# A change to a kernel

A Trainium2 kernel in raw Bass. Each change is traced through the code before it is run; then its result is given, and at the end why.

## The inputs

From the reference program:

~~~python
kernel_name = 'mk_cond_resid_d4_seqx_r4_20ee24'
~~~

The reference program's inputs, by name, type and shape:

~~~text
x: float32 [4, 512, 512]
cond_2048: float32 [4, 512]
L0_cond_W_emb: float32 [512, 1024]
L0_cond_b_emb: float32 [1024]
L0_cond_g_norm: float32 [512]
L0_cond_W_qkv: float32 [512, 1536]
L0_cond_g_q: float32 [32]
L0_cond_g_k: float32 [32]
L0_cond_W_out: float32 [512, 512]
L1_cond_W_ih: float32 [512, 1536]
L1_cond_W_hh: float32 [512, 1536]
L1_cond_b_ih: float32 [1536]
L1_cond_b_hh: float32 [1536]
L3_cond_b: float32 [512]
~~~

## The kernel

This version passes the check below. Parts that the changes do not touch are left out, as marked.

~~~python
import math
import concourse.bass as bass
from concourse import mybir
from contextlib import ExitStack
F32 = mybir.dt.float32
BF16 = mybir.dt.bfloat16
ALU = mybir.AluOpType
ACT = mybir.ActivationFunctionType
AX = mybir.AxisListType
B, T, D, HEADS = 4, 512, 512, 16
P = 128
C = D // P
NG = 4
DH = D // HEADS
TAPS = B
PAD = TAPS - 1
TP = T + PAD
TB = T // P
NI = C * B
EPS = 1e-6
NS = C * B
R_COND, R_GN, R_B3, R_BES, R_BEH, R_BN, R_GQ, R_GK, NR = 0, 4, 5, 6, 7, 8, 9, 10, 11
def build(nc, x, vec, w_emb, w_qk, w_v, w_out, w_rz, w_n, w_hh, b_rz, out):
    with ExitStack() as ctx:
        def sb(name, shape, dt=F32):
            return ctx.enter_context(nc.sbuf_tensor(name, shape, dt))
        def sem(name):
            return ctx.enter_context(nc.semaphore(name))
        ps = ctx.enter_context(nc.psum_tensor("ps", [P, 8 * 512], F32))
        bank = [ps[:, 512 * i:512 * i + 512] for i in range(8)]
        whh = sb("whh", [P, C, 3 * D])
        seq = sb("seq", [P, NI, TP])
        vecT = sb("vecT", [P, C, NR])
        ident = sb("ident", [P, P])
        arena = sb("arena", [P, 36608])
        def at(first, n):
            return arena[:, first:first + n]
        used = [0]
        def take(n):
            used[0] += n
            return at(used[0] - n, n)
# ... lines 42 to 55 left out
        NPT = 3
# ... lines 57 to 75 left out
        seq_cb = seq[:].rearrange("p (c b) t -> p c b t", c=C)
        s_apart = sem("s_apart")
        s_whh, s_wih, s_brz = sem("s_whh"), sem("s_wih"), sem("s_brz")
        PQ, PK, SS, OB = 4, 5, 6, 7
# ... lines 80 to 92 left out
        wrz = at(0, 8 * D).rearrange("p (k n) -> p k n", k=C)
        wn = at(8 * D, 4 * D).rearrange("p (k n) -> p k n", k=C)
        n_early = at(8192, C * 3 * P).rearrange("p (c b t) -> p c b t", c=C, b=3)
        gi_n = at(9728, NI * (T + 1)).rearrange("p (i t) -> p i t", i=NI)
        bias_rz = at(18432, 2 * D)
        bias_hh = at(19456, 2 * D)
        stg = (at(20992, 2 * D), at(22016, 2 * D), at(20992, 2 * D), at(6144, 2 * D))
        SLOT, RING, HALF = 384, 16, 8
        ring = at(19456, RING * SLOT).rearrange("p (s n) -> p s n", s=RING)
        gi_d = nc.dram_tensor("gi_d", (B, T, 2 * NG, P), F32).ap()
        s_wn, g_bias, g_sum, g_clear, s_bhn = sem("s_wn"), sem("g_bias"), sem("g_sum"), sem("g_clear"), sem("s_bhn")
        g_unit, g_take, g_last, g_n = sem("g_unit"), sem("g_take"), sem("g_last"), sem("g_n")
        g_store = [sem(f"g_store{b}") for b in range(B)]
        s_ring = [sem("s_ring0"), sem("s_ring1")]
        UNIT = (("n", 0), ("n", 1), (0, 0), (0, 1), ("n", 2), (1, 0), (1, 1), ("n", 3), (2, 0), (2, 1))
        FINAL = (PQ, PK, 0, 1)
        def broadcast(v):
            return v.rearrange("(a n) -> a n", a=1).broadcast_to([P, v.shape[0]])
        def gate_of(c):
            return gi_n.rearrange("p (h b c) t -> p h c b t", h=2, c=2)[:, c // 2, c % 2]
        def load_ring(e, half, first):
            slots = slice(HALF * half, HALF * half + HALF)
            for g in range(NG):
                e.dma_start(ring[32 * g:32 * g + B, slots, 0:2 * P],
                            gi_d[:, first:first + HALF, 2 * g:2 * g + 2, :].rearrange("b t q n -> b t (q n)")
                            ).then_inc(s_ring[half], 16)
        def has_v(n):
            return n < 0 or (n % 4 >= 2 and n // 4 + 1 < B)
        def has_out(n):
            return n >= 4 and n % 4 < 2
        def v_of(n, i):
            return n // 4 + 1, 2 * (n % 2) + i
        def out_of(n, i):
            return n // 4 - 1, 2 * (n % 2) + i
        def has_x(n):
            return n in (1, 5, 9)
        with nc.Block() as block:
            @block.sync
            def _(e):
                e.dma_start(vecT[:].rearrange("p c r -> p (c r)"), vec).then_inc(l_vec, 16)
                e.dma_start(seq_cb[:, :, 0, PAD:TP], x[:, :, 0, :]).then_inc(l_x[0], 16)
                for c in range(2):
                    e.dma_start(wqk[:, c].rearrange("p s k n -> p (s k n)"), w_qk[:, c, :]).then_inc(l_qk[c], 16)
                e.dma_start(wv.rearrange("p k n -> p (k n)"), w_v).then_inc(l_v, 16)
                for c in range(2, C):
                    e.dma_start(wqk[:, c].rearrange("p s k n -> p (s k n)"), w_qk[:, c, :]).then_inc(l_qk[c], 16)
                e.dma_start(seq_cb[:, :, 1, PAD:TP], x[:, :, 1, :]).then_inc(l_x[1], 16)
                e.dma_start(wout.rearrange("p k n -> p (k n)"), w_out).then_inc(l_out, 16)
                for b in range(2, B):
                    e.dma_start(seq_cb[:, :, b, PAD:TP], x[:, :, b, :]).then_inc(l_x[b], 16)
                e.dma_start(whh[:].rearrange("p k n -> p (k n)"), w_hh).then_inc(s_whh, 16)
                e.wait_ge(p_v, TB * B)
                e.dma_start(w_all[:, 8 * D:12 * D], w_n).then_inc(s_wn, 16)
                for s in range(2):
                    e.wait_ge(p_proj[s], NS)
                e.dma_start(w_all[:, 0:8 * D], w_rz).then_inc(s_wih, 16)
                for s in range(2):
                    e.wait_ge(d_n[s], NS)
                e.dma_start(bias_rz, broadcast(b_rz[0:2 * D])).then_inc(g_bias, 16)
                e.dma_start(bias_hh, broadcast(b_rz[2 * D:4 * D])).then_inc(g_bias, 16)
                for b in range(B):
                    if b + 1 < B:
                        e.wait_ge(g_take, UNIT.index((b, 1)) + 1)
                    else:
                        e.wait_ge(g_clear, 1)
                        for g in range(NG):
                            v = b_rz[4 * D + P * g:4 * D + P * g + P]
                            e.dma_start(ring[32 * g:32 * g + B, :, 2 * P:SLOT],
                                        v.rearrange("(a s n) -> a s n", a=1, s=1).broadcast_to([B, RING, P])).then_inc(s_bhn, 16)
                        e.wait_ge(g_take, len(UNIT) + 2)
                    e.dma_start(gi_d[b, 0:P].rearrange("t j n -> t (j n)"), stg[b]).then_inc(g_store[b], 16)
                for b in range(B):
                    e.wait_ge(g_store[b], 16)
                for half in range(2):
                    load_ring(e, half, HALF * half)
                e.wait_ge(s_bhn, NG * 16)
                e.wait_ge(s_whh, 16)
            @block.gpsimd
            def _(e):
                def wait(sem_, n):
                    e.wait_ge(sem_, n)
                    e.sem_inc(s_apart, 1)
                def add_shift(b):
                    for c in range(C):
                        wait(d_xn, C * b + c + 1)
                        e.tensor_scalar(xnT[:, c], xnT[:, c], modT[:, 1, c, b:b + 1], 0.0, ALU.add, ALU.add
                                        ).then_inc(g_xn, 1)
                def add_first(n):
                    wait(a_exp, 8 * n + 4)
                    if n:
                        wait(p_sum, n)
                    e.tensor_tensor(acc, pT[:, (4 * n) % NPT], pT[:, (4 * n + 1) % NPT], ALU.add).then_inc(g_acc, 1)
                def add_third(n):
                    wait(g_acc, 2 * n + 1)
                    wait(a_exp, 8 * n + 6)
                    e.tensor_tensor(acc, acc, pT[:, (4 * n + 2) % NPT], ALU.add).then_inc(g_acc, 1)
                e.memset(ident[:], 0.0).then_inc(g_const, 1)
                wait(g_const, 1)
                e.affine_select(out=ident[:], in_=ident[:], compare_op=ALU.not_equal, fill=1.0, base=0,
                                pattern=[[-1, P]], channel_multiplier=1).then_inc(g_const, 1)
                e.memset(seq[:, :, 0:PAD], 0.0).then_inc(g_const, 1)
                for n in range(NS):
                    add_first(n)
                    if has_x(n):
                        add_shift(n // 4 + 1)
                    add_third(n)
            @block.scalar
            def _(e):
                def squares_x(b):
                    e.wait_ge(l_x[b], 16)
                    if b:
                        e.wait_ge(p_xs, C * b)
                    for c in range(C):
                        e.activation(xsq[:, c], seq_cb[:, c, b, PAD:TP], ACT.Square).then_inc(a_xsq, 1)
                def rms_x(b):
                    e.wait_ge(p_xs, C * b + C)
# ... lines 209 to 212 left out
                    e.activation(rxb, rxb, ACT.Exp, scale=-0.5).then_inc(a_rx, 1)
                def keep(s, n):
                    e.wait_ge(p_proj[s], n + 1)
                    if n:
                        e.wait_ge(d_n[s], n)
                    e.activation(raw[:, s], bank[PQ + s], ACT.Copy).then_inc(a_raw[s], 1)
                    if n:
                        e.wait_ge(p_norm[s], n)
                    e.activation(sqb[:, s], bank[PQ + s], ACT.Square).then_inc(a_sq[s], 1)
                def rms(s, n):
                    e.wait_ge(p_norm[s], n + 1)
                    e.activation(rnb[:, s], bank[SS], ACT.Ln, bias=eps[:], scale=1.0 / DH).then_inc(a_ln[s], 1)
                    e.wait_ge(a_ln[s], n + 1)
                    e.activation(rnb[:, s], rnb[:, s], ACT.Exp, scale=-0.5).then_inc(a_rn[s], 1)
                def values(n, i):
                    b, t = v_of(n, i)
                    e.wait_ge(p_v, TB * b + t + 1)
                    if b >= 2:
                        e.wait_ge(p_pv, 4 * C * (b - 1))
                    e.activation(v_nat[:, b % 2, t], bank[PQ + i], ACT.Copy).then_inc(a_v, 1)
                def tops(n):
                    e.wait_ge(p_top, n + 1)
                    e.activation(mT[:], bank[SS], ACT.Copy).then_inc(a_top, 1)
# ... lines 236 to 310 left out
            def _(e):
                def scale_x(b):
                    e.wait_ge(a_rx, 2 * b + 2)
                    if b:
                        for s in range(2):
                            e.wait_ge(p_proj[s], C * b)
                        e.wait_ge(p_v, TB * b)
                    for c in range(C):
                        e.scalar_tensor_tensor(xnT[:, c], seq_cb[:, c, b, PAD:TP], modT[:, 0, c, b:b + 1], rxb,
# ... lines 320 to 327 left out
                def maxima(n, j):
                    e.wait_ge(p_s, 4 * n + j + 1)
                    for h in range(2):
                        e.tensor_reduce(top[:, n % 2, NG * j + 2 * h:NG * j + 2 * h + 2],
                                        ps[:, 1024 * h:1024 * h + 1024].rearrange("p (g n) -> p g n", g=2),
                                        AX.X, ALU.max).then_inc(d_max, 1)
                def split(n):
# ... lines 335 to 337 left out
                    if n:
                        e.wait_ge(p_top, n)
                    e.tensor_scalar(th[:, :, :, 0], m, -1.0, None, ALU.mult).then_inc(d_hi, 1)
                    e.wait_ge(d_hi, n + 1)
                    e.scalar_tensor_tensor(th[:, :, :, 1], m, -1.0, th[:, :, :, 0], ALU.mult, ALU.subtract
                                           ).then_inc(d_top, 1)
                def heads_out(n):
                    b, c = divmod(n, C)
                    e.wait_ge(a_rsum, n + 1)
                    if b >= 2:
                        e.wait_ge(p_out, C * (b - 1))
                    e.tensor_tensor(oT[:, b % 2, c], bank[OB], rsum, ALU.mult).then_inc(d_o, 1)
                def add_out(n, i):
                    b, c = out_of(n, i)
                    e.wait_ge(p_out, C * b + c + 1)
                    e.tensor_tensor(seq_cb[:, c, b, PAD:TP], seq_cb[:, c, b, PAD:TP], bank[PQ + i], ALU.add
                                    ).then_inc(d_out, 1)
                def take(u):
                    e.wait_ge(g_unit, u + 1)
                    b, q = UNIT[u]
                    if b == "n":
                        e.tensor_copy(n_early[:, q].rearrange("p b t -> p (b t)"), bank[PQ + u % 2][:, 0:3 * P]
                                      ).then_inc(g_take, 1)
                    else:
                        if b == 2 and q == 0:
                            e.wait_ge(g_store[0], 16)
                        part = slice(D * q, D * q + D)
                        e.tensor_tensor(stg[b][:, part], bank[PQ + u % 2], bias_rz[:, part], ALU.add).then_inc(g_take, 1)
                def sum_biases():
                    e.wait_ge(g_bias, 32)
                    e.tensor_tensor(bias_rz, bias_rz, bias_hh, ALU.add).then_inc(g_sum, 1)
                    e.wait_ge(g_sum, 1)
                k = d_const
# ... lines 371 to 382 left out
                e.wait_ge(l_vec, 16)
                e.tensor_scalar(gqs[:], vecT[:, 0, R_GQ:R_GQ + 1], float(DH) ** -0.5, None, ALU.mult).then_inc(k, 1)
                e.wait_ge(p_emb, 1)
                e.transpose(sT[:], bank[PQ][:, 0:256].rearrange("p (q c i) -> p q c i", q=2, c=C)).then_inc(d_turn, 1)
# ... lines 387 to 391 left out
                e.scalar_tensor_tensor(modT[:, 0], modT[:, 0], 1.0, vecT[:, :, R_GN:R_GN + 1].broadcast_to([P, C, B]),
                                       ALU.add, ALU.mult).then_inc(d_mod, 1)
                e.wait_ge(d_mod, 3)
                scale_x(0)
# ... lines 396 to 405 left out
                for c in range(C):
                    d = wout[:, c, P * c:P * c + P]
                    e.tensor_tensor(d, d, ident[:], ALU.add).then_inc(d_wout, 1)
                for s in range(2):
                    for c in range(C):
# ... lines 411 to 438 left out
                    if has_out(n):
                        add_out(n, 0)
                for u in range(3, len(UNIT)):
                    take(u)
                heads_out(NS - 1)
                for b in range(B - 1):
                    e.wait_ge(g_store[b], 16)
                e.wait_ge(d_o, NS)
                e.memset(ring.rearrange("p s n -> p (s n)"), 0.0).then_inc(g_clear, 1)
                for c in range(C):
                    e.wait_ge(p_out, C * (B - 1) + c + 1)
                    e.tensor_tensor(seq_cb[:, c, B - 1, PAD:TP], seq_cb[:, c, B - 1, PAD:TP], bank[FINAL[c]], ALU.add
                                    ).then_inc(d_out, 1)
                for q in range(2):
                    part = slice(D * q, D * q + D)
                    e.wait_ge(g_last, q + 1)
                    e.tensor_tensor(stg[B - 1][:, part], bank[2 + q], bias_rz[:, part], ALU.add).then_inc(g_take, 1)
                e.wait_ge(p_pv, 4 * NS)
                e.memset(gi_n[:, :, T], 0.0)
            @block.tensor
            def _(e):
                def product(dst, w, v, start, stop):
                    for g in range(NG):
                        rows = slice(32 * g, 32 * g + 32)
                        last = e.matmul(dst[rows], w[:, rows], v, start=start, stop=stop)
                    return last
# ... lines 465 to 472 left out
                def project(s, n, chunks):
                    b, c = divmod(n, C)
                    for k in chunks:
# ... lines 476 to 487 left out
                        if k == C - 1:
                            last.then_inc(p_proj[s], 1)
                def free(e, m, i, n):
                    if m >= -2 and has_v(m):
                        b, t = v_of(m, i)
                        e.wait_ge(a_v, TB * b + t + 1)
                    elif has_out(m):
                        b, c = out_of(m, i)
# ... lines 496 to 541 left out
                def tile_x(n, i, chunks):
                    if has_v(n):
                        value_tile(n, i, chunks)
                    elif has_out(n):
                        out_tile(n, i, chunks)
# ... lines 547 to 752 left out
        used[0] = 33840
        def tile(shape):
            v = take(math.prod(shape[1:]))
            if len(shape) == 2:
                return v
            if len(shape) == 3:
                return v.rearrange("p (a b) -> p a b", a=shape[1])
            return v.rearrange("p (a b c) -> p a b c", a=shape[1], b=shape[2])
        BW = 104
        RZ_AT = [min(BW * j, 2 * D - BW) for j in range(-(-2 * D // BW))]
        N_AT = [P + min(BW * j, T - P - BW) for j in range(-(-(T - P) // BW))]
        BLOCKS = []
        for i in range(TB - 1):
            BLOCKS += [("rz", i + 1, b, first) for b in range(B) for first in RZ_AT]
            for first in (N_AT[0:2], N_AT[2:3], N_AT[3:4])[i]:
                BLOCKS += [("n", first, c, b) for c in range(C) for b in range(B)]
        NBLOCKS = len(BLOCKS)
        N_RZ = [sum(x[0] == "rz" for x in BLOCKS[:q]) for q in range(NBLOCKS + 1)]
        NH = NI // 2
        HS = 3 * NH
        hb = tile([P, 2, 2, HS + 1])
        trn = tile([P, 2, 2, P])
        trz = tile([P, 2, 64])
        r_d0 = tile([P, 2, 2 * NH])
        pre = tile([P, 2, 2 * NH])
        z_d0 = tile([P, 2, HS])
        zero = tile([P, P])
        prd = tile([P, 2, TAPS * NI * 2])
        blk = tile([P, 2, BW])
        fixed = tile([P, C, P])
        moving = tile([P, C, BW])
        st = {n: sem(n) for n in ("s_clear", "s_open", "s_h", "s_rn", "s_z", "s_tr", "s_sig", "s_pre",
                                  "s_tanh", "s_seed_rn", "s_seed_z", "s_x3", "s_pool", "s_part", "s_taken")}
        s_kept = [sem("s_kept0"), sem("s_kept1")]
        s_pair = [sem("s_pair0"), sem("s_pair1")]
        RN, RZ, FB = (0, 1), (2, 3), 4
        N_CLEAR = 9
        def h_of(u, h):
            return hb[:, u, h, 0:HS].rearrange("p (i s) -> p i s", s=3)[:, :, 2]
        POOL_OPS = 9
        s_store = sem("out_store")
        stores = [(P * i, P) for i in range(TB - 1)] + [(T - P, 64), (T - 64, 32), (T - 32, 32)]
        def store(e, first, n):
            e.wait_ge(st["s_pool"], POOL_OPS * ((first + n) // 2))
            e.dma_start(out[:, :, first:first + n], seq[:, :, first:first + n]).then_inc(s_store, 16)
        with nc.Block() as block:
            @block.sync
            def _(e):
                def bring_pair(q, v):
                    kind, a, b, c = BLOCKS[q]
                    ks = slice(2 * v, 2 * v + 2)
                    if kind == "rz":
                        held, held_before = (a, b), BLOCKS[q - 1][1:3] if q else None
                        weights, src = seq_cb[:, ks, b, PAD + P * a:PAD + P * a + P], wrz[:, ks, c:c + BW]
                    else:
                        held, held_before = (a, b), BLOCKS[q - 1][1:3]
                        weights, src = wn[:, ks, P * b:P * b + P], seq_cb[:, ks, c, PAD + a:PAD + a + BW]
                    if held == held_before:
                        e.sem_inc(s_pair[v], 16)
                    else:
                        e.dma_start(fixed[:, ks, :], weights).then_inc(s_pair[v], 16)
                    e.dma_start(moving[:, ks, :], src).then_inc(s_pair[v], 16)
                def keep(q):
                    kind, tile_, b, first = BLOCKS[q]
                    if kind == "rz":
                        e.wait_ge(st["s_taken"], q + 2)
                        skip = RZ_AT[-2] + BW - first if first == RZ_AT[-1] else 0
                        rows = gi_d[b, P * tile_:P * tile_ + P].rearrange("t j n -> t (j n)")
                        e.dma_start(rows[:, first + skip:first + BW], blk[:, N_RZ[q] % 2, skip:BW]).then_inc(s_kept[N_RZ[q] % 2], 16)
                def next_half(first):
                    e.wait_ge(st["s_seed_z"], 2 * (first - HALF))
                    load_ring(e, first // HALF % 2, first)
                for i in range(2):
                    e.sem_inc(s_kept[i], 16)
                for v in range(2):
                    bring_pair(0, v)
                for step in range(2, T, 2):
                    q = step // 2 - 1
                    if q < NBLOCKS:
                        if q + 1 < NBLOCKS:
                            for v in range(2):
                                e.wait_ge(st["s_part"], 2 * q + v + 1)
                                bring_pair(q + 1, v)
                        keep(q)
                    if step % HALF == 0 and step + HALF < T:
                        first = step + HALF
                        if first % P == 0:
                            for i in range(2):
                                e.wait_ge(s_kept[i], 16 * (1 + first // P * B * len(RZ_AT) // 2))
                        next_half(first)
                    if step % P == 16 and step > P:
                        store(e, *stores[step // P - 1])
                e.wait_ge(st["s_seed_z"], 2 * T)
                e.sem_inc(s_ring[0], 16 * NG)
                for first, n in stores[TB - 1:]:
                    store(e, first, n)
                e.wait_ge(s_store, 16 * len(stores))
            @block.vector
            def _(e):
                def step(t, u):
                    def count(v):
                        return v if isinstance(v, int) else e.snap(v)
                    half = (count(2 * t + 1), count(2 * t + 2))
                    h4 = count(2 * t + 4)
                    now = count(t + PAD)
                    def turn_rn(h):
                        e.wait_ge(st["s_rn"], half[h])
                        e.transpose(trn[:, h].rearrange("p q (i c s) -> p q c i s", c=2, s=2)[:, :, :, :, 0],
                                    bank[RN[h]][:, 0:P].rearrange("p (q c i) -> p q c i", q=2, c=2)
                                    ).then_inc(st["s_tr"], 1)
                    def turn_z(h):
                        e.wait_ge(st["s_z"], half[h])
                        e.transpose(trz[:, h].rearrange("p (i c) -> p c i", c=2),
                                    bank[RZ[h]][:, 0:64].rearrange("p (c i) -> p c i", c=2)
                                    ).then_inc(st["s_tr"], 1)
                    def scan_n(h):
                        e.wait_ge(st["s_sig"], half[h])
                        e.tensor_tensor_scan(pre[:, h], r_d0[:, h], trn[:, h, 1, 0:2 * NH], 0.0,
                                             ALU.mult, ALU.add).then_inc(st["s_pre"], 1)
                    def scan_h(h):
                        e.wait_ge(st["s_tanh"], half[h])
                        e.tensor_tensor_scan(hb[:, 1 - u, h, 0:HS], z_d0[:, h], hb[:, u, h, 1:HS + 1], 0.0,
                                             ALU.mult, ALU.add).then_inc(st["s_h"], 1)
                    turn_rn(0)
                    turn_z(0)
                    scan_n(0)
                    turn_rn(1)
                    scan_h(0)
                    turn_z(1)
                    scan_n(1)
                    scan_h(1)
                    e.wait_ge(st["s_h"], h4)
                    x_now = seq[:, :, bass.ds(now, 1)].rearrange("p (h c b) t -> p h c (b t)", h=2, c=2)
                    e.tensor_tensor(x_now, x_now,
                                    hb[:, 1 - u, :, 0:HS].rearrange("p h (b c s) -> p h c b s", c=2, s=3)[:, :, :, :, 2],
                                    ALU.add).then_inc(st["s_x3"], 1)
                def take(q):
                    kind, a, b, c = BLOCKS[q]
                    e.wait_ge(st["s_part"], 2 * q + 2)
                    if kind == "rz":
                        e.wait_ge(s_kept[N_RZ[q] % 2], 16 * (1 + N_RZ[q] // 2))
                        e.tensor_tensor(blk[:, N_RZ[q] % 2], bank[FB][:, 0:BW], bias_rz[:, c:c + BW], ALU.add
                                        ).then_inc(st["s_taken"], 1)
                    else:
                        e.tensor_scalar(gate_of(b)[:, c, a:a + BW], bank[FB][:, 0:BW], vecT[:, b, R_BN:R_BN + 1], None,
                                        ALU.add).then_inc(st["s_taken"], 1)
                c = st["s_clear"]
                for v in (hb.rearrange("p u h w -> p (u h w)"), r_d0, zero, seq2[:, :, 0:PAD],
                          trn.rearrange("p h q w -> p (h q w)")):
                    e.memset(v, 0.0).then_inc(c, 1)
                e.memset(z_d0.rearrange("p h w -> p (h w)"), 0.0).then_inc(c, 1)
                e.wait_ge(c, 6)
                e.memset(z_d0.rearrange("p h (i s) -> p (h i) s", s=3)[:, :, 1], -1.0).then_inc(c, 1)
                for h in range(2):
                    e.tensor_copy(h_of(0, h).rearrange("p (b c) -> p b c", b=B),
                                  vecT[:, 2 * h:2 * h + 2, 0:B].rearrange("p c b -> p b c")).then_inc(c, 1)
                e.wait_ge(c, N_CLEAR)
                e.sem_inc(st["s_h"], 2)
                e.sem_inc(st["s_taken"], 1)
                for q in range(NBLOCKS):
                    for v in range(2):
                        step(2 * q + v, v)
                    take(q)
                with e.Fori(NBLOCKS, T // 2) as it:
                    for v in range(2):
                        step(it * 2 + v, v)
            @block.scalar
            def _(e):
                e.wait_ge(st["s_clear"], N_CLEAR)
                e.preload_act_table_set("sigmoid_and_others")
                n_in = trn[:, :, 1, 0:2 * NH].rearrange("p h (i s) -> p h i s", s=2)[:, :, :, 1]
                def bring(t):
                    e.activation(n_in, gi_n[:, :, bass.ds(t, 1)].rearrange("p (h i) a -> p h (i a)", h=2), ACT.Copy)
                def seed_rn(h, s):
                    e.activation(bank[RN[h]][:, 0:P].rearrange("p (q n) -> p q n", q=2),
                                 at(19456 + SLOT * s + 64 * h, 512).rearrange("p (q w) -> p q w", q=2)[:, :, 0:64], ACT.Copy).then_inc(st["s_seed_rn"], 1)
                def seed_z(h, s):
                    e.activation(bank[RZ[h]][:, 0:64], ring[:, s, P + 64 * h:P + 64 * h + 64], ACT.Copy
                                 ).then_inc(st["s_seed_z"], 1)
                e.wait_ge(st["s_open"], 1)
                e.wait_ge(s_ring[0], 16 * NG)
                for h in range(2):
                    seed_rn(h, 0)
                for h in range(2):
                    seed_z(h, 0)
                bring(0)
                with e.Fori(0, T // RING) as it:
                    for v in range(RING):
                        u = v % 2
                        t = it * RING + v
                        s = (v + 1) % RING
                        half = (e.snap(2 * t + 1), e.snap(2 * t + 2))
                        turned = [e.snap(4 * t + i) for i in (1, 2, 3, 4)]
                        following = e.snap(t + 1)
                        def reset(h):
                            e.wait_ge(st["s_tr"], turned[2 * h])
                            e.activation(r_d0[:, h].rearrange("p (i s) -> p i s", s=2)[:, :, 1],
                                         trn[:, h, 0, 0:2 * NH].rearrange("p (i s) -> p i s", s=2)[:, :, 0],
                                         ACT.Sigmoid).then_inc(st["s_sig"], 1)
                        def update(h):
                            e.wait_ge(st["s_tr"], turned[2 * h + 1])
                            e.activation(z_d0[:, h].rearrange("p (i s) -> p i s", s=3)[:, :, 2], trz[:, h, 0:NH],
                                         ACT.Sigmoid)
                        def new(h):
                            e.wait_ge(st["s_pre"], half[h])
                            e.activation(hb[:, u, h, 1:HS + 1].rearrange("p (i s) -> p i s", s=3)[:, :, 0:3:2],
                                         pre[:, h].rearrange("p (i s) -> p i s", s=2)[:, :, 1:2].broadcast_to([P, NH, 2]),
                                         ACT.Tanh).then_inc(st["s_tanh"], 1)
                        if s % HALF == 0:
                            e.wait_ge(s_ring[s // HALF], (it + (1 if s else 2)) * (16 * NG))
                        reset(0)
                        seed_rn(0, s)
                        update(0)
                        new(0)
                        reset(1)
                        seed_rn(1, s)
                        update(1)
                        new(1)
                        seed_z(0, s)
                        seed_z(1, s)
                        bring(following)
            @block.tensor
            def _(e):
                wv = whh[:].rearrange("p c (q G n) -> p c q G n", q=3, G=NG)
                def step(t, u):
                    half = (e.snap(2 * t + 1), e.snap(2 * t + 2))
                    def products(dst, gates, h, k2):
                        n = len(range(3)[gates]) * 64
                        for k in (2 * k2, 2 * k2 + 1):
                            hv = h_of(u, k // 2).rearrange("p (b c) -> p b c", c=2)[:, :, k % 2]
                            for G in range(NG):
                                last = e.matmul(bank[dst[h]][32 * G:32 * G + B, 0:n], hv,
                                                wv[:, k, gates, G, 64 * h:64 * h + 64],
                                                start=False, stop=k2 == 1 and k == C - 1, skip_group_check=True)
                        return last
                    rn, z = slice(0, 3, 2), slice(1, 2)
                    e.wait_ge(st["s_h"], half[0])
                    e.wait_ge(st["s_seed_rn"], half[0])
                    products(RN, rn, 0, 0)
                    e.wait_ge(st["s_seed_rn"], half[1])
                    products(RN, rn, 1, 0)
                    e.wait_ge(st["s_h"], half[1])
                    products(RN, rn, 0, 1).then_inc(st["s_rn"], 1)
                    e.wait_ge(st["s_seed_z"], half[0])
                    products(RZ, z, 0, 0)
                    products(RZ, z, 0, 1).then_inc(st["s_z"], 1)
                    products(RN, rn, 1, 1).then_inc(st["s_rn"], 1)
                    e.wait_ge(st["s_seed_z"], half[1])
                    products(RZ, z, 1, 0)
                    products(RZ, z, 1, 1).then_inc(st["s_z"], 1)
                def part(v, q):
                    if v == 0:
                        e.wait_ge(st["s_taken"], e.snap(q + 1))
                    e.wait_ge(s_pair[v], e.snap(q * 32 + 32))
                    for k in (2 * v, 2 * v + 1):
                        for g in range(NG):
                            rows = slice(32 * g, 32 * g + 32)
                            last = e.matmul(bank[FB][rows, 0:BW], fixed[:, k, rows], moving[:, k, :],
                                            start=k == 0, stop=k == C - 1)
                    last.then_inc(st["s_part"], 1)
                e.wait_ge(st["s_clear"], N_CLEAR)
                for b in RN + RZ:
                    for G in range(NG):
                        last = e.matmul(bank[b][32 * G:32 * G + B, 0:P], zero[:, 0:B], zero, start=True, stop=True)
                last.then_inc(st["s_open"], 1)
                with e.Fori(0, NBLOCKS // 2) as it:
                    for w in range(2):
                        q = e.snap(it * 2 + w)
                        for v in range(2):
                            step(q * 2 + v, v)
                            part(v, q)
                with e.Fori(NBLOCKS, T // 2) as it:
                    for v in range(2):
                        step(it * 2 + v, v)
            @block.gpsimd
            def _(e):
                e.wait_ge(st["s_clear"], N_CLEAR)
                s = st["s_pool"]
                def wait(sem_, n):
                    e.wait_ge(sem_, n)
                    e.sem_inc(s_apart, 1)
                with e.Fori(0, T // 2) as it:
                    t = e.snap(it * 2)
                    t3 = e.snap(it * 2 + PAD)
                    wait(st["s_x3"], it * 2 + 2)
                    def conv(src, n):
                        for k in range(TAPS):
                            w = 2 * NI
                            last = e.tensor_tensor(prd[:, 0, w * k:w * k + w].rearrange("p (i s) -> p i s", s=2),
                                                   tap[:, k], src[:, :, bass.ds(t + k, 2)], ALU.mult)
                        last.then_inc(s, 1)
                        wait(s, it * POOL_OPS + n)
                        e.tensor_tensor(prd[:, 1, 0:64], prd[:, 0, 0:64], prd[:, 0, 64:128], ALU.add).then_inc(s, 1)
                        wait(s, it * POOL_OPS + n + 1)
                        e.tensor_tensor(prd[:, 1, 64:96], prd[:, 1, 0:32], prd[:, 1, 32:64], ALU.add).then_inc(s, 1)
                        wait(s, it * POOL_OPS + n + 2)
                    part = prd[:, 1, 64:96].rearrange("p (i s) -> p i s", s=2)
                    conv(seq, 1)
                    e.tensor_tensor(seq2[:, :, bass.ds(t3, 2)], seq[:, :, bass.ds(t3, 2)], part, ALU.add).then_inc(s, 1)
                    wait(s, it * POOL_OPS + 4)
                    conv(seq2, 5)
                    e.tensor_tensor(prd[:, 1, 96:128].rearrange("p (i s) -> p i s", s=2), part, b3x[:], ALU.add).then_inc(s, 1)
                    wait(s, it * POOL_OPS + 8)
                    e.tensor_tensor(seq[:, :, bass.ds(t, 2)], seq2[:, :, bass.ds(t3, 2)],
                                    prd[:, 1, 96:128].rearrange("p (i s) -> p i s", s=2), ALU.add).then_inc(s, 1)
                    wait(s, it * POOL_OPS + 9)
_INS = ['x', 'cond_2048', 'L0_cond_W_emb', 'L0_cond_b_emb', 'L0_cond_g_norm', 'L0_cond_W_qkv', 'L0_cond_g_q',
        'L0_cond_g_k', 'L0_cond_W_out', 'L1_cond_W_ih', 'L1_cond_W_hh', 'L1_cond_b_ih', 'L1_cond_b_hh', 'L3_cond_b']
def kernel(**inputs):
# ... lines 1062 to 1064 left out
    x, cond, W_emb, b_emb, g_norm, W_qkv, g_q, g_k, W_out, W_ih, W_hh, b_ih, b_hh, b3 = [np.asarray(inputs[n]) for n in _INS]
    def rows(w):
        return w.reshape(C, P, -1).transpose(1, 0, 2)
    def by_group(w):
        return w.reshape(-1, w.shape[-1] // D, C, NG, DH).transpose(0, 1, 3, 2, 4).reshape(w.shape)
    def rz_blocks(w):
        return by_group(w).reshape(-1, 2, NG, P).transpose(0, 2, 1, 3).reshape(w.shape)
    def by_feature(v):
        return v.reshape(C, P).T
    def by_head(g):
        return np.broadcast_to(np.tile(g, NG)[:, None], (P, C))
# ... lines 1076 to 1094 left out
    for name, a in laid.items():
        a = np.ascontiguousarray(a)
        arrays[f"in_{name}"] = a
        args.append(nc.dram_tensor(f"in_{name}", a.shape, mybir.dt.from_np(a.dtype), kind="ExternalInput").ap())
    args.append(nc.dram_tensor("out_0", (P, NI, T), F32, kind="ExternalOutput").ap())
# ... lines 1100 to 1103 left out
~~~

## The check

Each version is built for the chip and then run in the instruction-level simulator with its race detector on. The run must end, and the outputs must be finite and agree with the reference within bounds. A version can fail by a data race, a semaphore race, a deadlock, NaN or inf, wrong values, a read of memory that it has not written, or a refusal by the build. The simulator fills memory that was never written with NaN and refuses most reads of bytes that still belong to an earlier tile. The race detector takes semaphore waits and drains, with what follows from them, as order. Queue order serves between TensorE's matmuls and transposes, except in the row-tile case below; on another engine it does not order a compute instruction's write after an earlier compute instruction's read, whatever the distance. It also counts as data races, when nothing orders them, two engines on one PSUM bank and 32-partition quadrant, reads included; two matmuls from different row tiles of one tiling mode into one bank and quadrant; and two Pool instructions in which different Q7 cores both read or both write the same 16 partitions, the cores being counted from each operand's start partition. A wait on an engine's compute instruction covers its earlier compute instructions. Most reads of SBUF or PSUM bytes last written under another tensor's name are refused, padding included.

## Change 1, to the kernel above

~~~diff
--- before.py
+++ after.py
@@ -99,7 +99,7 @@
         stg = (at(20992, 2 * D), at(22016, 2 * D), at(20992, 2 * D), at(6144, 2 * D))
         SLOT, RING, HALF = 384, 16, 8
         ring = at(19456, RING * SLOT).rearrange("p (s n) -> p s n", s=RING)
-        gi_d = nc.dram_tensor("gi_d", (B, T, 2 * NG, P), F32).ap()
+        gi_d = nc.dram_tensor("gi_d", (T // 32, B, 32, 2 * NG, P), F32).ap()
         s_wn, g_bias, g_sum, g_clear, s_bhn = sem("s_wn"), sem("g_bias"), sem("g_sum"), sem("g_clear"), sem("s_bhn")
         g_unit, g_take, g_last, g_n = sem("g_unit"), sem("g_take"), sem("g_last"), sem("g_n")
         g_store = [sem(f"g_store{b}") for b in range(B)]
@@ -114,7 +114,7 @@
             slots = slice(HALF * half, HALF * half + HALF)
             for g in range(NG):
                 e.dma_start(ring[32 * g:32 * g + B, slots, 0:2 * P],
-                            gi_d[:, first:first + HALF, 2 * g:2 * g + 2, :].rearrange("b t q n -> b t (q n)")
+                            gi_d[first // 32, :, first % 32:first % 32 + HALF, 2 * g:2 * g + 2, :].rearrange("b t q n -> b t (q n)")
                             ).then_inc(s_ring[half], 16)
         def has_v(n):
             return n < 0 or (n % 4 >= 2 and n // 4 + 1 < B)
@@ -160,9 +160,10 @@
                             e.dma_start(ring[32 * g:32 * g + B, :, 2 * P:SLOT],
                                         v.rearrange("(a s n) -> a s n", a=1, s=1).broadcast_to([B, RING, P])).then_inc(s_bhn, 16)
                         e.wait_ge(g_take, len(UNIT) + 2)
-                    e.dma_start(gi_d[b, 0:P].rearrange("t j n -> t (j n)"), stg[b]).then_inc(g_store[b], 16)
+                    for q in range(P // 32):
+                        e.dma_start(gi_d[q, b].rearrange("t j n -> t (j n)"), stg[b][32 * q:32 * q + 32]).then_inc(g_store[b], 16)
                 for b in range(B):
-                    e.wait_ge(g_store[b], 16)
+                    e.wait_ge(g_store[b], P // 32 * 16)
                 for half in range(2):
                     load_ring(e, half, HALF * half)
                 e.wait_ge(s_bhn, NG * 16)
@@ -360,7 +361,7 @@
                                       ).then_inc(g_take, 1)
                     else:
                         if b == 2 and q == 0:
-                            e.wait_ge(g_store[0], 16)
+                            e.wait_ge(g_store[0], P // 32 * 16)
                         part = slice(D * q, D * q + D)
                         e.tensor_tensor(stg[b][:, part], bank[PQ + u % 2], bias_rz[:, part], ALU.add).then_inc(g_take, 1)
                 def sum_biases():
@@ -442,7 +443,7 @@
                     take(u)
                 heads_out(NS - 1)
                 for b in range(B - 1):
-                    e.wait_ge(g_store[b], 16)
+                    e.wait_ge(g_store[b], P // 32 * 16)
                 e.wait_ge(d_o, NS)
                 e.memset(ring.rearrange("p s n -> p (s n)"), 0.0).then_inc(g_clear, 1)
                 for c in range(C):
@@ -758,16 +759,15 @@
             if len(shape) == 3:
                 return v.rearrange("p (a b) -> p a b", a=shape[1])
             return v.rearrange("p (a b c) -> p a b c", a=shape[1], b=shape[2])
-        BW = 104
-        RZ_AT = [min(BW * j, 2 * D - BW) for j in range(-(-2 * D // BW))]
-        N_AT = [P + min(BW * j, T - P - BW) for j in range(-(-(T - P) // BW))]
-        BLOCKS = []
-        for i in range(TB - 1):
-            BLOCKS += [("rz", i + 1, b, first) for b in range(B) for first in RZ_AT]
-            for first in (N_AT[0:2], N_AT[2:3], N_AT[3:4])[i]:
-                BLOCKS += [("n", first, c, b) for c in range(C) for b in range(B)]
-        NBLOCKS = len(BLOCKS)
-        N_RZ = [sum(x[0] == "rz" for x in BLOCKS[:q]) for q in range(NBLOCKS + 1)]
+        AW, NW = 114, 55
+        CW = 2 * NW
+        RZ_AT = [min(AW * j, 2 * D - AW) for j in range(-(-2 * D // AW))]
+        N_AT = [min(a, T - NW) for a in range(P, T, NW)]
+        RZ_BLOCKS = [(g, first) for g in range(P // 32, T // 32) for first in RZ_AT]
+        N_BLOCKS = [(first, c, b) for first in N_AT for c in range(C) for b in (0, 2)]
+        BODIES = 2 * len(N_BLOCKS)
+        NRZ = len(RZ_BLOCKS)
+        assert NRZ <= BODIES and 4 * BODIES <= T
         NH = NI // 2
         HS = 3 * NH
         hb = tile([P, 2, 2, HS + 1])
@@ -778,74 +778,86 @@
         z_d0 = tile([P, 2, HS])
         zero = tile([P, P])
         prd = tile([P, 2, TAPS * NI * 2])
-        blk = tile([P, 2, BW])
-        fixed = tile([P, C, P])
-        moving = tile([P, C, BW])
+        blk = tile([P, 2, AW])
+        used[0] = 6144
+        a_fixed = tile([P, C, P])
+        a_moving = tile([P, C, AW])
+        n_fixed = tile([P, 2, P])
+        n_moving = tile([P, 2, CW])
         st = {n: sem(n) for n in ("s_clear", "s_open", "s_h", "s_rn", "s_z", "s_tr", "s_sig", "s_pre",
-                                  "s_tanh", "s_seed_rn", "s_seed_z", "s_x3", "s_pool", "s_part", "s_taken")}
+                                  "s_tanh", "s_seed_rn", "s_seed_z", "s_x3", "s_pool", "s_rzpart", "s_ataken", "s_npart", "s_nfree",
+                                  "s_nseed", "s_npair")}
         s_kept = [sem("s_kept0"), sem("s_kept1")]
-        s_pair = [sem("s_pair0"), sem("s_pair1")]
-        RN, RZ, FB = (0, 1), (2, 3), 4
+        s_apair = [sem("s_apair0"), sem("s_apair1")]
+        RN, RZ, FA, FN = (0, 1), (2, 3), 4, 5
         N_CLEAR = 9
         def h_of(u, h):
             return hb[:, u, h, 0:HS].rearrange("p (i s) -> p i s", s=3)[:, :, 2]
         POOL_OPS = 9
         s_store = sem("out_store")
-        stores = [(P * i, P) for i in range(TB - 1)] + [(T - P, 64), (T - 64, 32), (T - 32, 32)]
-        def store(e, first, n):
+        stores = [(P * i, P, 4 * j, 4) for i in range(TB - 1) for j in range(4)]
+        stores += [(T - P, 64, 0, NI), (T - 64, 32, 0, NI), (T - 32, 32, 0, NI)]
+        def store(e, first, n, item, items):
             e.wait_ge(st["s_pool"], POOL_OPS * ((first + n) // 2))
-            e.dma_start(out[:, :, first:first + n], seq[:, :, first:first + n]).then_inc(s_store, 16)
+            e.dma_start(out[:, item:item + items, first:first + n], seq[:, item:item + items, first:first + n]).then_inc(s_store, 16)
         with nc.Block() as block:
             @block.sync
             def _(e):
-                def bring_pair(q, v):
-                    kind, a, b, c = BLOCKS[q]
+                def bring_rz(q, v):
+                    if q >= NRZ:
+                        e.sem_inc(s_apair[v], 32)
+                        return
+                    g, first = RZ_BLOCKS[q]
                     ks = slice(2 * v, 2 * v + 2)
-                    if kind == "rz":
-                        held, held_before = (a, b), BLOCKS[q - 1][1:3] if q else None
-                        weights, src = seq_cb[:, ks, b, PAD + P * a:PAD + P * a + P], wrz[:, ks, c:c + BW]
+                    if first == 0:
+                        e.dma_start(a_fixed[:, ks, :].rearrange("p k (b t) -> p (k b) t", b=B),
+                                    seq[:, 2 * B * v:2 * B * v + 2 * B, PAD + 32 * g:PAD + 32 * g + 32]).then_inc(s_apair[v], 16)
                     else:
-                        held, held_before = (a, b), BLOCKS[q - 1][1:3]
-                        weights, src = wn[:, ks, P * b:P * b + P], seq_cb[:, ks, c, PAD + a:PAD + a + BW]
-                    if held == held_before:
-                        e.sem_inc(s_pair[v], 16)
-                    else:
-                        e.dma_start(fixed[:, ks, :], weights).then_inc(s_pair[v], 16)
-                    e.dma_start(moving[:, ks, :], src).then_inc(s_pair[v], 16)
+                        e.sem_inc(s_apair[v], 16)
+                    e.dma_start(a_moving[:, ks, :], wrz[:, ks, first:first + AW]).then_inc(s_apair[v], 16)
+                def bring_n(r):
+                    first, c, b = N_BLOCKS[r // 2]
+                    e.dma_start(n_fixed, wn[:, 2 * (r % 2):2 * (r % 2) + 2, P * c:P * c + P]).then_inc(st["s_npair"], 16)
+                    for i in range(2):
+                        e.dma_start(n_moving[:, i].rearrange("p (b t) -> p b t", b=2),
+                                    seq_cb[:, 2 * (r % 2) + i, b:b + 2, PAD + first:PAD + first + NW]).then_inc(st["s_npair"], 16)
                 def keep(q):
-                    kind, tile_, b, first = BLOCKS[q]
-                    if kind == "rz":
-                        e.wait_ge(st["s_taken"], q + 2)
-                        skip = RZ_AT[-2] + BW - first if first == RZ_AT[-1] else 0
-                        rows = gi_d[b, P * tile_:P * tile_ + P].rearrange("t j n -> t (j n)")
-                        e.dma_start(rows[:, first + skip:first + BW], blk[:, N_RZ[q] % 2, skip:BW]).then_inc(s_kept[N_RZ[q] % 2], 16)
+                    e.wait_ge(st["s_ataken"], q + 2)
+                    g, first = RZ_BLOCKS[q]
+                    skip = RZ_AT[-2] + AW - first if first == RZ_AT[-1] else 0
+                    rows = gi_d[g].rearrange("b t j n -> (b t) (j n)")
+                    e.dma_start(rows[:, first + skip:first + AW], blk[:, q % 2, skip:AW]).then_inc(s_kept[q % 2], 16)
                 def next_half(first):
+                    if first % 32 == 0 and first >= P:
+                        done = len(RZ_AT) * (first // 32 - P // 32 + 1)
+                        for i in range(2):
+                            e.wait_ge(s_kept[i], 16 * (1 + (done + 1 - i) // 2))
                     e.wait_ge(st["s_seed_z"], 2 * (first - HALF))
                     load_ring(e, first // HALF % 2, first)
                 for i in range(2):
                     e.sem_inc(s_kept[i], 16)
                 for v in range(2):
-                    bring_pair(0, v)
-                for step in range(2, T, 2):
-                    q = step // 2 - 1
-                    if q < NBLOCKS:
-                        if q + 1 < NBLOCKS:
+                    bring_rz(0, v)
+                bring_n(0)
+                for q in range(T // 4):
+                    step = 4 * q
+                    if step % HALF == 0 and 0 < step < T - HALF:
+                        next_half(step + HALF)
+                    if q < BODIES:
+                        if q + 1 < BODIES:
                             for v in range(2):
-                                e.wait_ge(st["s_part"], 2 * q + v + 1)
-                                bring_pair(q + 1, v)
-                        keep(q)
-                    if step % HALF == 0 and step + HALF < T:
-                        first = step + HALF
-                        if first % P == 0:
-                            for i in range(2):
-                                e.wait_ge(s_kept[i], 16 * (1 + first // P * B * len(RZ_AT) // 2))
-                        next_half(first)
-                    if step % P == 16 and step > P:
-                        store(e, *stores[step // P - 1])
+                                e.wait_ge(st["s_rzpart"], 2 * q + v + 1)
+                                bring_rz(q + 1, v)
+                            e.wait_ge(st["s_npart"], q + 1)
+                            bring_n(q + 1)
+                        if q < NRZ:
+                            keep(q)
+                    if step > P and step % P in (16, 20, 24, 28):
+                        store(e, *stores[4 * (step // P - 1) + (step % P - 16) // 4])
                 e.wait_ge(st["s_seed_z"], 2 * T)
                 e.sem_inc(s_ring[0], 16 * NG)
-                for first, n in stores[TB - 1:]:
-                    store(e, first, n)
+                for s in stores[4 * (TB - 1):]:
+                    store(e, *s)
                 e.wait_ge(s_store, 16 * len(stores))
             @block.vector
             def _(e):
@@ -886,16 +898,25 @@
                     e.tensor_tensor(x_now, x_now,
                                     hb[:, 1 - u, :, 0:HS].rearrange("p h (b c s) -> p h c b s", c=2, s=3)[:, :, :, :, 2],
                                     ALU.add).then_inc(st["s_x3"], 1)
-                def take(q):
-                    kind, a, b, c = BLOCKS[q]
-                    e.wait_ge(st["s_part"], 2 * q + 2)
-                    if kind == "rz":
-                        e.wait_ge(s_kept[N_RZ[q] % 2], 16 * (1 + N_RZ[q] // 2))
-                        e.tensor_tensor(blk[:, N_RZ[q] % 2], bank[FB][:, 0:BW], bias_rz[:, c:c + BW], ALU.add
-                                        ).then_inc(st["s_taken"], 1)
-                    else:
-                        e.tensor_scalar(gate_of(b)[:, c, a:a + BW], bank[FB][:, 0:BW], vecT[:, b, R_BN:R_BN + 1], None,
-                                        ALU.add).then_inc(st["s_taken"], 1)
+                def take_rz(q):
+                    e.wait_ge(st["s_rzpart"], 2 * q + 2)
+                    if q >= NRZ:
+                        e.sem_inc(st["s_ataken"], 1)
+                        return
+                    first = RZ_BLOCKS[q][1]
+                    e.wait_ge(s_kept[q % 2], 16 * (1 + q // 2))
+                    e.tensor_tensor(blk[:, q % 2], bank[FA][:, 0:AW], bias_rz[:, first:first + AW], ALU.add
+                                    ).then_inc(st["s_ataken"], 1)
+                def seed_n(r):
+                    if r:
+                        e.wait_ge(st["s_nfree"], r)
+                    c = N_BLOCKS[r][1]
+                    e.tensor_copy(bank[FN][:, 0:CW], vecT[:, c, R_BN:R_BN + 1].broadcast_to([P, CW])).then_inc(st["s_nseed"], 2)
+                def take_n(r):
+                    first, c, b = N_BLOCKS[r]
+                    e.wait_ge(st["s_npart"], 2 * r + 2)
+                    e.tensor_copy(gate_of(c)[:, b:b + 2, first:first + NW], bank[FN][:, 0:CW].rearrange("p (b t) -> p b t", b=2)
+                                  ).then_inc(st["s_nfree"], 1)
                 c = st["s_clear"]
                 for v in (hb.rearrange("p u h w -> p (u h w)"), r_d0, zero, seq2[:, :, 0:PAD],
                           trn.rearrange("p h q w -> p (h q w)")):
@@ -908,12 +929,19 @@
                                   vecT[:, 2 * h:2 * h + 2, 0:B].rearrange("p c b -> p b c")).then_inc(c, 1)
                 e.wait_ge(c, N_CLEAR)
                 e.sem_inc(st["s_h"], 2)
-                e.sem_inc(st["s_taken"], 1)
-                for q in range(NBLOCKS):
-                    for v in range(2):
-                        step(2 * q + v, v)
-                    take(q)
-                with e.Fori(NBLOCKS, T // 2) as it:
+                e.sem_inc(st["s_ataken"], 1)
+                e.wait_ge(st["s_open"], 1)
+                seed_n(0)
+                for q in range(BODIES):
+                    for v in range(4):
+                        step(4 * q + v, v % 2)
+                        if v == 0 and q and q % 2 == 0:
+                            seed_n(q // 2)
+                        if v == 2:
+                            take_rz(q)
+                        if v == 3 and q % 2 == 1:
+                            take_n(q // 2)
+                with e.Fori(2 * BODIES, T // 2) as it:
                     for v in range(2):
                         step(it * 2 + v, v)
             @block.scalar
@@ -1000,28 +1028,40 @@
                     e.wait_ge(st["s_seed_z"], half[1])
                     products(RZ, z, 1, 0)
                     products(RZ, z, 1, 1).then_inc(st["s_z"], 1)
-                def part(v, q):
+                def part_rz(v, q):
                     if v == 0:
-                        e.wait_ge(st["s_taken"], e.snap(q + 1))
-                    e.wait_ge(s_pair[v], e.snap(q * 32 + 32))
+                        e.wait_ge(st["s_ataken"], e.snap(q + 1))
+                    e.wait_ge(s_apair[v], e.snap(q * 32 + 32))
                     for k in (2 * v, 2 * v + 1):
                         for g in range(NG):
                             rows = slice(32 * g, 32 * g + 32)
-                            last = e.matmul(bank[FB][rows, 0:BW], fixed[:, k, rows], moving[:, k, :],
+                            last = e.matmul(bank[FA][rows, 0:AW], a_fixed[:, k, rows], a_moving[:, k, :],
                                             start=k == 0, stop=k == C - 1)
-                    last.then_inc(st["s_part"], 1)
+                    last.then_inc(st["s_rzpart"], 1)
+                def part_n(q):
+                    e.wait_ge(st["s_nseed"], e.snap(q + 1))
+                    e.wait_ge(st["s_npair"], e.snap(q * 48 + 48))
+                    for k in range(2):
+                        for g in range(NG):
+                            rows = slice(32 * g, 32 * g + 32)
+                            last = e.matmul(bank[FN][rows, 0:CW], n_fixed[:, k, rows], n_moving[:, k, :],
+                                            start=False, stop=k == 1, skip_group_check=True)
+                    last.then_inc(st["s_npart"], 1)
                 e.wait_ge(st["s_clear"], N_CLEAR)
                 for b in RN + RZ:
                     for G in range(NG):
                         last = e.matmul(bank[b][32 * G:32 * G + B, 0:P], zero[:, 0:B], zero, start=True, stop=True)
+                for G in range(NG):
+                    last = e.matmul(bank[FN][32 * G:32 * G + 32, 0:P], zero[:, 0:32], zero, start=True, stop=True)
                 last.then_inc(st["s_open"], 1)
-                with e.Fori(0, NBLOCKS // 2) as it:
-                    for w in range(2):
-                        q = e.snap(it * 2 + w)
-                        for v in range(2):
-                            step(q * 2 + v, v)
-                            part(v, q)
-                with e.Fori(NBLOCKS, T // 2) as it:
+                with e.Fori(0, BODIES) as it:
+                    for v in range(4):
+                        step(it * 4 + v, v % 2)
+                        if v < 2:
+                            part_rz(v, it)
+                        elif v == 2:
+                            part_n(it)
+                with e.Fori(2 * BODIES, T // 2) as it:
                     for v in range(2):
                         step(it * 2 + v, v)
             @block.gpsimd
~~~

### Trace

1. The diff in order.
- `gi_d` becomes (16, 4, 32, 8, 128), and `load_ring` indexes it by group.
- Prologue stores become four DMAs per batch on `g_store[b]`; three waits rise to 64.
- New constants are AW 114, NW 55, CW 110. `RZ_BLOCKS`, `N_BLOCKS` and `BODIES` replace `BLOCKS`.
- `a_fixed`, `a_moving`, `n_fixed`, `n_moving` sit at arena 6144. Semaphores are renamed or added; banks are FA 4 and FN 5.
- `stores` is split by item, and the sync loop now advances four steps per trip.
- Vector gets `take_rz`, `seed_n`, `take_n`; TensorE gets `part_rz`, `part_n`, and FN is opened by zero matmuls.

2. Counts. `RZ_AT` has 9 entries, 0 to 798, then 910, with 12 groups: NRZ = 108. `N_AT` is 128, 183, 238, 293, 348, 403, 457; times 4 chunks and 2 batch pairs that is 56 blocks, BODIES = 112. The assert reads 108 <= 112 and 448 <= 512. True.

3. Space. The tiles from 33840 take 100+512+128+32+32+48+128+256+228 = 1464 words, ending at 35304 < 36608. The new ones take 512+456+256+220 = 1444, giving 6144 to 7588. `wn` ends at 6144, `gi_n` starts at 9728, and seq2's apparent range lies above the ring. `stg[3]` (6144 to 7168) is read by stores that sync waits for before block one ends. Where `tap` and `b3x` live is left out, so nothing rests on it.

4. Prologue `gi_d`. Is any store partly awaited? Each batch posts 4 × 16 = 64, and the sync wait, the reuse wait in `take` and the wait before clearing the ring all ask 64. `gi_d[q, b]` is [32, 1024], matching 32 partitions of `stg[b]`. `load_ring` at first = 24 reads group 0, rows 24 to 31. Eight divides 32, so no load crosses a group.

5. RZ operand order. `a_fixed` is filled as (b t) from seq items 8v to 8v+7, which are chunks 2v, 2v+1 by batch. Output partition is 32b + t; `gi_d[g]` viewed "(b t) (j n)" matches. Last block: skip = 798+114-910 = 2, so columns 912 to 1023 come from `blk` 2 to 113. Correct, and disjoint from its neighbour.

6. RZ handshakes. `part_rz(0, q)` waits `s_ataken` >= q+1: the initial 1 plus takes 0 to q-1, so FA is free. `s_apair[v]` must reach 32q+32, and each `bring_rz` adds 32. Bring q+1 starts only after `s_rzpart` >= 2q+v+1, so half v is not being read. `take_rz(q)` waits `s_kept` at 16(1+q//2), meaning keep q-2 landed, so only one DMA per semaphore is in flight. For q = 108 to 111 `bring_rz` and `take_rz` only move semaphores. Could the sequencer's increment for 108 pass take 107's? It follows `s_rzpart` >= 218, whose matmuls waited `s_ataken` >= 109, which includes take 107.

7. Is the ring ever loaded before its group is stored? Group g ends with block 9(g-3)-1. `next_half(128)` runs at q = 30, after keeps 0 to 8; first = 480 runs at q = 118, after keep 107. The waits count even keeps (done+1)//2 and odd done//2, plus the initial 16: for done = 9 that is 96 and 80. Exact.

8. N accumulation. Does a DVE seed survive `start=False`? The Trainium skill's PSUM page says a matmul without first_mm adds where the bit is set, and VectorE writes do not change bits. The opening matmuls use `start=True` on every quadrant over columns 0 to 127, leaving those bits set; 110 columns lie inside, and nothing later starts a group in bank 5. `seed_n(0)` waits `s_open`. Seed r makes `s_nseed` 2r+2; parts 2r and 2r+1 ask 2r+1 and 2r+2. The next part asks 2r+3, met only by seed r+1, which follows `take_n(r)` through `s_nfree`. No two engines meet in the bank.

9. `then_inc(st["s_nseed"], 2)` on a tensor_copy. The skill's overview says compute semaphores increment by 1, and no other printed compute instruction adds more. Would the build refuse 2? No printed line shows a builder check; DMA increments and `sem_inc` take larger values. This stays a real doubt.

10. N operands. Part r loads `wn` chunks 2(r%2) and +1 with matching seq chunks; three DMAs post 48, the wait is 48q+48, and refill waits `s_npart`. `take_n` writes [P, 2, 55] from fp32 PSUM to SBUF: legal. Column 457 is written twice with the same sums, ordered by `s_nfree`.

11. Deadlines. Start 128+55j is finished in body 16j+15, at step 64j+63. j = 0: 63 before 128; j = 3: 255 before 293; j = 6: 447 before 457. Scalar's `bring` follows `s_tr` waits on later DVE transposes, so the takes are covered. Seq tokens are fetched before `x_now` changes them: RZ group 15 loads end before step 432, token 480. The order runs DMA, `s_npair` or `s_apair`, matmul, `s_rn`, DVE.

12. Cyclic waits. TensorE body: step 0, RZ half 0, step 1, RZ half 1, step 2, N, step 3. Vector takes RZ after step 2, seeds after step 0, and takes N after step 3. Each wait refers to work already placed earlier. Sync at q = 2 waits `s_seed_z` >= 16, met by scalar at t = 6, and the data is needed at t = 15. At q = 111 no further bring is made. Both tails run steps 448 to 511.

13. Stores. Step 144 gives index 0, 156 gives 3, 272 gives 4, 412 gives 11; three follow, 15 in all. Each waits for Pool's final writes of its columns, and items 0 to 15 are covered.

14. Weighing. Counts, deadlines and buffer reuse close. The riskiest new access is the seeded FN accumulation, closed by the `start=True` opening of bank 5 and the `s_nseed`/`s_nfree` pair. The increment of 2 and the unseen placement of `tap` leave some doubt. The forecast is a pass.

Verdict before the run: it passes the check (chance of passing: 77 in 100).

### Result

The version passed the check. It also gave the right result on a Trainium2 chip.

## Why change 1 passed

A near version failed with a semaphore race:

~~~text
SemaphoreRace: DVE (I-1713) waits for semaphore $168 g_store0 >= 16, which can be met by SP (I-74) (incremented it to 16) and also by SP (I-77) (incremented it to 64): on hardware the wait may pass after either.
~~~

From that version to this one:

~~~diff
--- before.py
+++ after.py
@@ -362,5 +362,5 @@
                     else:
                         if b == 2 and q == 0:
-                            e.wait_ge(g_store[0], 16)
+                            e.wait_ge(g_store[0], P // 32 * 16)
                         part = slice(D * q, D * q + D)
                         e.tensor_tensor(stg[b][:, part], bank[PQ + u % 2], bias_rz[:, part], ALU.add).then_inc(g_take, 1)
~~~

The easiest place to break is the reuse of arena words 20992 to 22015. `stg[0]` and `stg[2]` are both `at(20992, 2 * D)`, so DVE must not write batch 2's sums until batch 0's store has been read.

Before the change that store was one DMA, and `e.wait_ge(g_store[0], 16)` covered it. Now `for q in range(P // 32)` issues four DMAs of 32 partitions. Each adds 16 to `g_store[0]`, so all have landed only at 64. `take` waits `P // 32 * 16` = 64.

The near version differs only in keeping 16 there. Its message names DVE I-1713, waiting for `g_store0 >= 16`, which SP I-74 (to 16) or SP I-77 (to 64) can meet. So the wait does not say which stores are done. The deciding rule is in the message and in the Trainium skill's DMA page: a DMA's engines finish independently, and DMAs in flight that share a semaphore can fill each other's count. DVE could then overwrite rows that a store has yet to read. That overwrite is not run.

64 is the sum of all four increments, so nothing short of all four can meet it. The sync wait before `load_ring` and the DVE wait before the ring `memset` use the same 64.

The trace in hindsight. The forecast was right. Step 4 decided it: "Each batch posts 4 × 16 = 64", with all three waits asking 64, the reuse wait in `take` among them. Step 14 ranked the seeded FN accumulation as riskier; no failing run supports that ranking.



The result settles step 9: neither the build nor the check refused `then_inc(st["s_nseed"], 2)` on a `tensor_copy`, and the chip run came out right. It also settles step 3's doubt about `tap` and `b3x`, whose places are in left-out lines: no overlap with the new tiles at 6144 to 7588 did harm. Step 3's words on `seq2` rested on left-out lines too.

To carry over. When one DMA is split into several on the same semaphore, recompute every wait on it as the full total, including the wait on another engine that guards reuse of the source buffer.
